# A change to a kernel

A Trainium2 kernel in raw Bass. Each change is traced through the code before it is run; then its result is given, and at the end why.

## The inputs

From the reference program:

~~~python
kernel_name = 'mk_xattn_seq_d2_seqx_r4_e37ab4'
~~~

The reference program's inputs, by name, type and shape:

~~~text
x: float32 [32, 128, 512]
ctx_2048: float32 [32, 128, 512]
mask_Bx1xSxS2_ff0: float32 [32, 1, 128, 128]
L0_xattn_w_qk: float32 [128, 128]
L0_xattn_w_v: float32 [128, 128]
L0_xattn_b_v: float32 [128]
L0_xattn_w_t: float32 [128, 128]
L0_xattn_b_t: float32 [128]
L1_xattn_Wq: float32 [512, 512]
L1_xattn_bq: float32 [512]
L1_xattn_Wk: float32 [512, 128]
L1_xattn_bk: float32 [128]
L1_xattn_Wv: float32 [512, 128]
L1_xattn_bv: float32 [128]
L1_xattn_Wo: float32 [512, 512]
L1_xattn_bo: float32 [512]
L1_xattn_gamma: float32 [512]
L1_xattn_beta: float32 [512]
~~~

## The kernel

This version passes the check below. Parts that the changes do not touch are left out, as marked.

~~~python
from contextlib import ExitStack
import numpy as np
import concourse.bass as bass
from concourse import mybir
F32 = mybir.dt.float32
F32R = mybir.dt.float32r
I32 = mybir.dt.int32
ALU = mybir.AluOpType
ACT = mybir.ActivationFunctionType
AX = mybir.AxisListType
P = 128
B = 32
PAIRS = B // 2
N = 512
KC = N // P
KV = 8
G = 4
HD = 16
# ... lines 19 to 22 left out
A0 = P + 2
# ... lines 24 to 69 stand in the diff
        def sb(name, shape, dt=F32):
            return es.enter_context(nc.sbuf_tensor(name, shape, dt))
        def ps(name, shape):
            return es.enter_context(nc.psum_tensor(name, shape, F32))
# ... lines 74 to 80 stand in the diff
        per_n, ln_eps, quarter, minus_half, three_halves = (
            cst[:, c:c + 1].broadcast_to([P, 2]) for c in range(C_LN, C_ALL))
        ident_r = sb("ident_r", [P, P], F32R)
        cols = sb("cols", [P, G + 3])
        bq_raw, bk_s, bv_s, b0_s = cols[:, 0:G], cols[:, G:G + 1], cols[:, G + 1:G + 2], cols[:, G + 2:G + 3]
        gram_h = sb("gram_h", [P, P], F32R)
        gram_l = sb("gram_l", [P, P], F32R)
        cw_h = sb("cw_h", [P, CW], F32R)
        cw_l = sb("cw_l", [P, CW], F32R)
        cb_s = sb("cb_s", [P, X0])
        att = sb("att", [P, 2, KC, N])
        setup = att[:].rearrange("p a b n -> p (a b n)")
        cw_s = setup[:, 4 * N:4 * N + CW]
        wqk_s, wv_s, wt_s, wtT_s = (setup[:, 5 * N + n * P:5 * N + (n + 1) * P] for n in range(4))
# ... lines 95 to 107 left out
        flag_col = sb("flag_col", [P, 2])
        flag_i = sb("flag_i", [1, 1], I32)
        xs = sb("xs", [P, 2, N])
        ys = sb("ys", [P, 2, N])
# ... lines 112 to 116 left out
        zh = sb("zh", [P, 2, N], F32R)
        zl = sb("zl", [P, 2, N], F32R)
        ta = sb("ta", [P, 2, KC, CW])
        negmax = sb("negmax", [P, 2, KC])
# ... lines 121 to 124 left out
        x2 = sb("x2", [P, KC, 2, P])
        x2h = sb("x2h", [P, KC, 2, P], F32R)
        x2l = sb("x2l", [P, KC, 2, P], F32R)
        eth, etl = x2h, x2l
        kh = sb("kh", [P, 2, P], F32R)
        kl = sb("kl", [P, 2, P], F32R)
        kph = sb("kph", [P, 2, 2, P], F32R)
        kpl = sb("kpl", [P, 2, 2, P], F32R)
        qstack = sb("qstack", [P, KV // 2, 2, G, P], F32R)
        kstack = sb("kstack", [P, 2, KV, P], F32R)
        vts = sb("vts", [P, 2, P])
        v2 = sb("v2", [P, 2, KV, 2 * HD])
        qh = sb("qh", [P, 2, G, P], F32R)
        ql = sb("ql", [P, 2, G, P], F32R)
        maxima = sb("maxima", [P, 2, KV // 2, 2, 2 * G])
# ... lines 140 to 145 stand in the diff
        res, outb = late[:, 0], late[:, 1]
        at = sb("at", [P, N])
        ath = sb("ath", [P, G, P], F32R)
        atl = sb("atl", [P, G, P], F32R)
        bns = sb("bns", [P, 2, 6])
# ... lines 151 to 168 stand in the diff
        x_in = es.enter_context(nc.semaphore("x_in"))
        y_in = es.enter_context(nc.semaphore("y_in"))
        mask_in = es.enter_context(nc.semaphore("mask_in"))
        qstack_in = [es.enter_context(nc.semaphore(f"qstack_in{p}")) for p in range(KV // 2)]
        maxrow_in = [es.enter_context(nc.semaphore(f"maxrow_in{p}")) for p in range(KV // 2)]
# ... lines 174 to 183 left out
        setup_pe = es.enter_context(nc.semaphore("setup_pe"))
        setup_dve = es.enter_context(nc.semaphore("setup_dve"))
# ... lines 186 to 191 left out
        wo_ready = es.enter_context(nc.semaphore("wo_ready"))
        mask_sums_done = es.enter_context(nc.semaphore("mask_sums_done"))
        flag_marks = es.enter_context(nc.semaphore("flag_marks"))
# ... lines 195 to 201 stand in the diff
                return
            eng.wait_ge(sem[name], value)
        RELEASE = {}
# ... lines 205 to 211 stand in the diff
                RELEASE[f"tva{j}{k}"] = ("ta_raw", 4 * j + k, 1)
# ... lines 213 to 229 stand in the diff
            _, prev, back = plan[name]
# ... lines 231 to 242 stand in the diff
            def load_x(pair):
                sp.dma_start(xs[:], x[bass.ts(pair, 2)].rearrange("b c n -> c b n")).then_inc(x_in, 16)
# ... lines 245 to 331 left out
            for j in range(2):
# ... lines 333 to 340 stand in the diff
                wait(pool, "tva_ps", i - 1, 4 * j + 3)
                nc.gpsimd.tensor_tensor(xh[:, j], xs[:, j], one_col, ALU.mult).then_inc(sem["xh_done"], 1)
# ... lines 343 to 402 left out
            def newton_root(q):
# ... lines 404 to 409 left out
                half, t, dev, shift = nv[:, 1], nv[:, 4], nv[:, 5], nv[:, 7]
                wait(pool, "ln_guess", q, 0)
                for old, new in ((yi[:].bitcast(F32), nv[:, 2]), (nv[:, 2], nv[:, 3]), (nv[:, 3], nv[:, 6])):
                    link(op(t, old, old, ALU.mult))
                    link(op(dev, t, half, ALU.mult))
# ... lines 415 to 421 stand in the diff
                    split_x(i + 1, 0)
# ... lines 423 to 437 left out
                if s3 and (s1 or s2):
                    scale_shift(i - 2, 1)
# ... lines 440 to 448 stand in the diff
            for j in range(2):
# ... lines 450 to 461 left out
        @block.tensor
# ... lines 463 to 487 stand in the diff
                mm(o[:, 0:X0], a, cw_l[:, 0:X0], start=False, stop=True).then_inc(sem["tva_ps"], 1)
            def energy(i, plan, j, n):
                name = f"en{j}{n}"
                if n == 0:
# ... lines 492 to 498 stand in the diff
                mm(o, b, zh[:, j], start=False, stop=True).then_inc(sem["en_ps"], 1)
            def attend(i, plan, j, h):
                name = f"b{j}{h}"
                if h == 0:
                    wait(pe, "tv_done", i, j)
# ... lines 504 to 510 stand in the diff
            def ctx_transpose(i, plan, j):
                name = f"et{j}"
                if j == 0:
# ... lines 514 to 543 stand in the diff
                    last = mm(o, wq_l[:, k, g], x2h[:, k], start=False, stop=k == KC - 1)
                last.then_inc(sem["q_ps"], 1)
            def residual_transpose(q, plan, i, j):
                name = f"r{j}"
# ... lines 548 to 554 stand in the diff
                if g == 0:
                    wait(pe, "kb_done", q, 0)
                for j in range(2):
                    for p in range(KV // 2):
                        name = f"mx{g}{p}"
# ... lines 560 to 615 stand in the diff
                    last = mm(o, atl[:, g], wo_h[:, g], start=False, stop=g == G - 1)
                last.then_inc(sem["wo_ps"], 1)
            def iteration(i, plan, s0, s1, s2, masked):
# ... lines 619 to 660 left out
                    energy(i, plan, 1, 3)
# ... lines 662 to 669 stand in the diff
                    attend(i, plan, 0, 0)
                    attend(i, plan, 0, 1)
                if s2:
                    for kv in range(4, KV):
                        scores(q, plan, i, 1, kv, masked)
                if s0:
                    z_project(i, plan, 0)
# ... lines 677 to 687 stand in the diff
                    out_project(q, plan, i, 1)
            iteration(-1, START, True, False, False, False)
# ... lines 690 to 697 stand in the diff
            def rest(masked):
                if masked:
# ... lines 700 to 716 left out
        def _(act):
            ident_f, copy_f, exp_f = ACT.Identity, ACT.Copy, ACT.Exp
# ... lines 719 to 756 stand in the diff
                                         ).then_inc(sem["v2_done"], 1)
            def x2_high(i, j):
                wait(act, "x2_done", i, j)
                wait(act, "v_ps", i, 0)
                nc.scalar.activation(x2h[:, :, j], x2[:, :, j], copy_f).then_inc(sem["x2h_done"], 1)
# ... lines 762 to 781 stand in the diff
                nc.scalar.activation(ath[:], at[:].rearrange("p (g l) -> p g l", g=G), copy_f
                                     ).then_inc(sem["ath_done"], 1)
# ... lines 784 to 789 left out
                                     ).then_inc(sem["nrm_done"], 1)
# ... lines 791 to 802 left out
            def iteration(i, plan, s0, s1, s2, s3, setup=False):
# ... lines 804 to 845 left out
                    exp_energy(i, plan, 1, 3)
# ... lines 847 to 857 stand in the diff
                    z_high(i, plan, 0)
                    z_high(i, plan, 1)
                if s1:
# ... lines 861 to 866 left out
# ... lines 867 to 873 stand in the diff
            iteration(2, FULL, True, True, True, True)
            with act.Fori(3, PAIRS - 1) as i:
                iteration(i, FULL, True, True, True, True)
# ... lines 877 to 880 left out
        def _(dve):
            tt, stt, cp = nc.vector.tensor_tensor, nc.vector.scalar_tensor_tensor, nc.vector.tensor_copy
            nc.vector.memset(cw_s[:, ONE:A0], 0.0)
# ... lines 884 to 899 stand in the diff
            tt(cw_l[:], cw_s, cw_h[:].bitcast(F32), ALU.subtract).then_inc(cw_ready, 1)
# ... lines 901 to 916 left out
            def setup_flag_marks():
                dve.wait_ge(mask_sums_done, 2)
# ... lines 919 to 934 stand in the diff
                wait(dve, "tv_done", i - 1, j)
                nc.vector.reciprocal(rowinv[:, j], rowsum[:, j]).then_inc(sem["rowinv_done"], 1)
            def layer0_out(i, plan, j):
# ... lines 938 to 944 stand in the diff
                nc.vector.reciprocal(colinv[:, j], colneg[:, j]).then_inc(sem["colinv_done"], 1)
                wait(dve, "colinv_done", i, j)
                for m in range(KC):
                    stt(ta[:, j, m, A0:A0 + P], att_v[:, m, 0:P], colinv[:, j, m:m + 1], ta[:, j, m, A0:A0 + P],
                        ALU.mult, ALU.add).then_inc(sem["pre_done"], 1)
                wait(dve, "pre_done", i, 4 * j + 3)
                wait(dve, "x2l_done", i - 1, j)
# ... lines 952 to 982 stand in the diff
                wait(dve, "m_ps", q - 1, 0)
# ... lines 984 to 986 left out
                red(high, heads.unsqueeze(3), AX.X, ALU.max).then_inc(sem["mrow_done"], 1)
                wait(dve, "mrow_done", q, 0)
                red(minus_high, high.bitcast(F32).unsqueeze(3), AX.X, ALU.max, negate=True).then_inc(sem["mrow_done"], 1)
                wait(dve, "mrow_done", q, 1)
                with nc.allow_low_precision(reason="two addends whose difference is rounded once, as the low part"):
                    red(low, maxima[:].rearrange("x t p j m -> x (p j) m t"), AX.X, ALU.add).then_inc(sem["mrow_done"], 1)
# ... lines 993 to 1017 stand in the diff
                nc.vector.bn_stats(bns[:, j], res[:, j]).then_inc(sem["bns_done"], 1)
# ... lines 1019 to 1022 left out
            def finish_last_rows():
# ... lines 1024 to 1029 left out
                tt(outb[:, 1], outb[:, 1], gamma_b[:], ALU.mult).then_inc(last_rows, 1)
                dve.wait_ge(last_rows, 2)
# ... lines 1032 to 1039 stand in the diff
                if s2:
# ... lines 1041 to 1073 left out
                if s1:
# ... lines 1075 to 1077 left out
                    energy_max(i, plan, 1, 2)
# ... lines 1079 to 1090 stand in the diff
                if setup:
                    setup_query_weights()
                    setup_flag_marks()
# ... lines 1094 to 1102 stand in the diff
            setup_kv_weights()
            iteration(0, START, FIRST, True, True, False, False, setup=True)
# ... lines 1105 to 1113 left out
def shape_constants():
    c = np.zeros((P, C_ALL), np.float32)
    c[:, C_ID:C_ID + P] = np.eye(P)
# ... lines 1117 to 1126 stand in the diff
            c[pair * MROWS + row, C_GMASK + g] = 1.0
            c[3 * 32 + row, C_MODD + 2 * j + odd] = 1.0
# ... lines 1129 to 1136 left out
    wo = np.asarray(L1_xattn_Wo).reshape(KV, G, HD, N).transpose(1, 0, 2, 3).reshape(N, N)
# ... lines 1138 to 1152 left out
~~~

## The check

Each version is built for the chip and then run in the instruction-level simulator with its race detector on. The run must end, and the outputs must be finite and agree with the reference within bounds. A version can fail by a data race, a semaphore race, a deadlock, NaN or inf, wrong values, a read of memory that it has not written, or a refusal by the build. The simulator fills memory that was never written with NaN and refuses most reads of bytes that still belong to an earlier tile.

## Change 1, to the kernel above

~~~diff
--- before.py
+++ after.py
@@ -24,46 +24,33 @@
 X0 = A0 + P
 CW = X0 + P
 BW = P + 2
+SWAP_HALVES = [(lane + HD) % (2 * HD) for lane in range(2 * HD)]
 MROWS = 2 * 2 * G * 2
 C_ID = 0
 C_KVMASK = C_ID + P
 C_ONES = C_KVMASK + KV
-C_GMASK = C_ONES + 2 * 2 * HD
+C_GMASK = C_ONES + 1
 C_ODD = C_GMASK + G
 C_MODD = C_ODD + 2
 C_LN = C_MODD + 4
 LN_CONSTANTS = (1.0 / N, LN_EPS, 0.25, -0.5, 1.5)
 C_ALL = C_LN + len(LN_CONSTANTS)
-GEN_USES = (
-    [(f"q{g}", 2) for g in range(G)]
-    + [("et0", 1), ("et1", 1), ("r0", 2), ("m", 2), ("mpad", 2), ("r1", 2)]
-    + [("k", 1), ("v", 1)]
-    + [("z0", 0), ("z1", 0), ("wo0", 2), ("vt0", 1), ("vt1", 1), ("wo1", 2)]
+GEN_USES = ()
+WIDE_USES = (
+    [("tva00", 1), ("tva01", 1), ("tva02", 1), ("tva03", 1), ("q0", 2), ("q1", 2), ("en00", 1), ("mx00", 2), ("mx01", 2), ("mx02", 2), ("mx03", 2), ("q2", 2), ("en01", 1), ("mx10", 2), ("mx11", 2), ("mx12", 2), ("mx13", 2), ("q3", 2), ("en02", 1), ("tva10", 1), ("tva11", 1), ("mx20", 2), ("mx21", 2), ("mx22", 2), ("mx23", 2), ("tva12", 1), ("tva13", 1), ("et0", 1), ("et1", 1), ("mx30", 2), ("mx31", 2), ("mx32", 2), ("mx33", 2), ("r0", 2), ("en03", 1), ("en10", 1), ("m", 2), ("r1", 2), ("k", 1), ("v", 1), ("en11", 1), ("en12", 1), ("en13", 1), ("st00", 2), ("st01", 2), ("st02", 2), ("st03", 2), ("st04", 2), ("st05", 2), ("st06", 2), ("st07", 2), ("o00", 2), ("o01", 2), ("st10", 2), ("st11", 2), ("st12", 2), ("st13", 2), ("b00", 1), ("b01", 1), ("st14", 2), ("st15", 2), ("st16", 2), ("st17", 2), ("z0", 0), ("z1", 0), ("wo0", 2), ("o10", 2), ("o11", 2), ("vt", 1), ("b10", 1), ("b11", 1), ("wo1", 2)]
 )
-WIDE_USES = (
-    [(f"tva0{k}", 1) for k in range(KC)]
-    + [("en00", 1)] + [(f"mx0{p}", 2) for p in range(4)] + [("en01", 1)] + [(f"mx1{p}", 2) for p in range(4)]
-    + [("en02", 1)] + [("tva10", 1), ("tva11", 1)] + [(f"mx2{p}", 2) for p in range(4)]
-    + [("tva12", 1), ("tva13", 1)] + [(f"mx3{p}", 2) for p in range(4)]
-    + [("en03", 1), ("en10", 1), ("en11", 1), ("en12", 1), ("en13", 1)]
-    + [(f"st0{kv}", 2) for kv in range(8)]
-    + [(f"st1{kv}", 2) for kv in range(4)] + [("b00", 1), ("b01", 1)]
-    + [(f"st1{kv}", 2) for kv in range(4, KV)] + [("b10", 1), ("b11", 1)]
-)
-GEN_SLOTS, WIDE_SLOTS = 2, 4
-def ring(uses, slots, stages, stages_before):
-    now = [n for n, s in uses if s in stages]
-    before = [n for n, s in uses if s in stages_before]
-    assert len(now) % slots == 0 and len(before) % slots == 0
+GEN_SLOTS, WIDE_SLOTS = 0, 8
+def ring(uses, first, slots, stages, past):
+    at, held = past
+    held = {bank: (name, back + 1) for bank, (name, back) in held.items()}
     plan = {}
-    for at, name in enumerate(now):
-        if at >= slots:
-            plan[name] = (at % slots, now[at - slots], 0)
-        elif before:
-            plan[name] = (at % slots, before[len(before) - slots + at], 1)
-        else:
-            plan[name] = (at % slots, None, 0)
-    return plan
+    for name, stage in uses:
+        if stage in stages:
+            bank = first + at
+            plan[name] = (bank, *held.get(bank, (None, 0)))
+            held[bank] = (name, 0)
+            at = (at + 1) % slots
+    return plan, (at, held)
 def build_xattn(nc, x, ctx, mask, w_qk, w_v, w_t, b_t, Wq, Wk, Wv, Wo, bo, gamma, beta, columns, consts, out):
     es = ExitStack()
     with es:
@@ -74,7 +61,7 @@
         cst = sb("cst", [P, C_ALL])
         ident = cst[:, C_ID:C_ID + P]
         kvmask = cst[:, C_KVMASK:C_KVMASK + KV]
-        ones_eo = cst[:, C_ONES:C_ONES + 4 * HD].rearrange("p (o c) -> p o c", o=2)
+        ones = cst[:, C_ONES:C_ONES + 1]
         gmask = cst[:, C_GMASK:C_GMASK + G]
         parity = cst[:, C_ODD:C_ODD + 2]
         row_heads = cst[96:96 + MROWS, C_MODD:C_MODD + 4]
@@ -140,6 +127,7 @@
         mrow = sb("mrow", [P, KV // 2, 2, 2, 2 * G], F32R)
         mrep = sb("mrep", [P, G, P], F32R)
         prob = sb("prob", [P, KV, G * P])
+        sides = sb("sides", [P, 2, G * P])
         stage_o = prob[:, 0:G]
         stage_kv = x2[:].rearrange("p a j l -> p (a j l)").rearrange("p (w k c) -> p w k c", w=2, k=KC)
         all_masks = prob[:].rearrange("p k n -> p (k n)")
@@ -151,18 +139,15 @@
         mv = sb("mv", [P, 2, 2])
         nv = sb("nv", [P, 8, 2])
         yi = sb("yi", [P, 2], I32)
-        wide = ps("wide", [P, WIDE_SLOTS, N])
-        gen = ps("gen", [P, GEN_SLOTS, N])
-        den = ps("den", [P, N])
-        outt = ps("outt", [P, N])
+        banks = ps("banks", [P, GEN_SLOTS + WIDE_SLOTS, N])
         SEMS = dict(
             xh_done=2, x_split=2, yh_done=2, y_split=2, kb_done=1, kp_done=1, ta_done=4, tv_done=2, xrb_done=2, gam_done=2, out_ready=2, ln_var=6, ln_step=13,
-            z_ps=2, tva_ps=8, et_ps=2, k_ps=1, v_ps=1, vt_ps=2, en_ps=8, b_ps=4,
-            q_ps=4, r_ps=2, mx_ps=16, m_ps=1, st_ps=16, den_ps=2, o_ps=2, wo_ps=2,
+            z_ps=2, tva_ps=8, et_ps=2, k_ps=1, v_ps=1, vt_ps=1, en_ps=8, b_ps=4,
+            q_ps=4, r_ps=2, mx_ps=16, m_ps=1, st_ps=16, o_ps=4, wo_ps=2,
             zh_done=2, exp_done=8, ta_raw=8, eth_done=2, kh_done=1, vts_done=1, v2_done=4, x2h_done=2,
-            qh_done=4, xr_done=2, prob_done=16, ath_done=2, nrm_done=2,
+            qh_done=4, xr_done=2, prob_done=16, side_done=4, ath_done=2, nrm_done=2,
             zl_done=2, negmax_done=8, rowinv_done=2, colneg_done=2, colinv_done=2, pre_done=8,
-            x2_done=2, x2l_done=2, etl_done=2, kl_done=1, ql_done=4, max_done=16, mrow_done=3, mrep_done=1, dinv_done=2,
+            x2_done=2, x2l_done=2, etl_done=2, kl_done=1, ql_done=4, max_done=16, mrow_done=3, mrep_done=1, den_done=2, swap_done=2, dinv_done=2, val_done=2,
             at_done=2, atl_done=2, res_done=2, bns_done=2, ln_sums=1, ln_guess=1,
         )
         sem = {k: es.enter_context(nc.semaphore(k)) for k in SEMS}
@@ -195,7 +180,7 @@
         flag_ps = es.enter_context(nc.semaphore("flag_ps"))
         last_rows = es.enter_context(nc.semaphore("last_rows"))
         flag_ready = es.enter_context(nc.semaphore("flag_ready"))
-        zeros_ready = es.enter_context(nc.semaphore("zeros_ready"))
+        v2_ones = es.enter_context(nc.semaphore("v2_ones"))
         def wait(eng, name, pair, n):
             value = pair * SEMS[name] + (n + 1)
             if isinstance(value, int) and value <= 0:
@@ -205,7 +190,6 @@
         for j in range(2):
             RELEASE[f"z{j}"] = ("zl_done", j, 0)
             RELEASE[f"et{j}"] = ("etl_done", j, 1)
-            RELEASE[f"vt{j}"] = ("v2_done", 2 * j + 1, 1)
             RELEASE[f"r{j}"] = ("xr_done", j, 2)
             RELEASE[f"wo{j}"] = ("res_done", j, 2)
             for k in range(4):
@@ -213,17 +197,22 @@
                 RELEASE[f"en{j}{k}"] = ("exp_done", 4 * j + k, 1)
             for h in range(2):
                 RELEASE[f"b{j}{h}"] = ("pre_done", 4 * j + 2 * h + 1, 1)
+            for odd in range(2):
+                RELEASE[f"o{j}{odd}"] = ("val_done", j, 2)
             for kv in range(KV):
                 RELEASE[f"st{j}{kv}"] = ("prob_done", 8 * j + kv, 2)
         for g in range(G):
             RELEASE[f"q{g}"] = ("ql_done", g, 2)
             for p in range(KV // 2):
                 RELEASE[f"mx{g}{p}"] = ("max_done", 4 * g + p, 2)
-        RELEASE["m"] = RELEASE["mpad"] = ("mrep_done", 0, 2)
+        RELEASE["m"] = ("mrep_done", 0, 2)
+        RELEASE["vt"] = ("v2_done", 3, 1)
         RELEASE["k"] = ("kl_done", 0, 1)
         RELEASE["v"] = ("vts_done", 0, 1)
-        def plans(stages, before):
-            return {**ring(GEN_USES, GEN_SLOTS, stages, before), **ring(WIDE_USES, WIDE_SLOTS, stages, before)}
+        def plans(stages, past):
+            gen, gen_past = ring(GEN_USES, 0, GEN_SLOTS, stages, past[0])
+            wide, wide_past = ring(WIDE_USES, GEN_SLOTS, WIDE_SLOTS, stages, past[1])
+            return {**gen, **wide}, (gen_past, wide_past)
         def slot(plan, name):
             return plan[name][0]
         def wait_slot(eng, plan, name, i):
@@ -231,12 +220,13 @@
             if prev is not None:
                 signal, n, stage = RELEASE[prev]
                 wait(eng, signal, i - back + 1 - stage, n)
-        START = plans((0,), ())
-        FIRST = plans((0, 1), (0,))
-        SECOND = plans((0, 1, 2), (0, 1))
-        FULL = plans((0, 1, 2), (0, 1, 2))
-        NEXT_TO_LAST = plans((1, 2), (0, 1, 2))
-        LAST = plans((2,), (1, 2))
+        START, past = plans((0,), ((0, {}), (0, {})))
+        FIRST, past = plans((0, 1), past)
+        SECOND, past = plans((0, 1, 2), past)
+        FULL, full_past = plans((0, 1, 2), past)
+        assert [p[0] for p in full_past] == [p[0] for p in past]
+        NEXT_TO_LAST, past = plans((1, 2), full_past)
+        LAST, past = plans((2,), past)
         block = es.enter_context(nc.Block())
         @block.sync
         def _(sp):
@@ -333,8 +323,8 @@
                 sp.wait_ge(out_sem[j], 16 * PAIRS)
         @block.gpsimd
         def _(pool):
-            one_col = ones_eo[:, 0, 0:1].broadcast_to([P, N])
-            nc.gpsimd.memset(v2[:], 0.0).then_inc(zeros_ready, 1)
+            one_col = ones.broadcast_to([P, N])
+            nc.gpsimd.memset(v2[:], 1.0).then_inc(v2_ones, 1)
             def split_x(i, j):
                 if j == 0:
                     pool.wait_ge(x_in, i * 16 + 16)
@@ -415,7 +405,18 @@
                     link(op(t, dev, three_halves, ALU.add))
                     link(op(new, t, old, ALU.mult))
                 link(op(shift, shift, nv[:, 6], ALU.mult))
+            def x2_low(i, j):
+                wait(pool, "x2h_done", i, j)
+                wait(pool, "v_ps", i, 0)
+                nc.gpsimd.tensor_tensor(x2l[:, :, j], x2[:, :, j], x2h[:, :, j].bitcast(F32), ALU.subtract).then_inc(sem["x2l_done"], 1)
+            def at_low(q, j):
+                wait(pool, "ath_done", q, j)
+                wait(pool, "wo_ps", q, j - 1)
+                nc.gpsimd.tensor_tensor(atl[:], at[:].rearrange("p (g l) -> p g l", g=G), ath[:].bitcast(F32), ALU.subtract
+                   ).then_inc(sem["atl_done"], 1)
             def iteration(i, s1, s2, s3, split_next):
+                if s2:
+                    x2_low(i - 1, 1)
                 if s3:
                     variance(i - 2)
                 if split_next:
@@ -440,9 +441,15 @@
                 if s1:
                     scale_values(i, 1)
                     spread_k(i)
+                if s2:
+                    at_low(i - 1, 0)
+                if s1:
+                    x2_low(i, 0)
                 if split_next:
                     split_y(i + 1, 0)
                     split_y(i + 1, 1)
+                if s2:
+                    at_low(i - 1, 1)
             pool.wait_ge(cst_in, 16)
             for j in range(2):
                 split_x(0, j)
@@ -463,25 +470,25 @@
         def _(pe):
             mm = nc.tensor.matmul
             pe.wait_ge(wqk_in, 16)
-            mm(gen[:, 0, 0:P], wqk_s, wqk_s, start=True, stop=True)
+            mm(banks[:, 0, 0:P], wqk_s, wqk_s, start=True, stop=True)
             pe.wait_ge(w0_in, 16 * 4)
             pe.wait_ge(cst_in, 16)
-            nc.tensor.transpose(den[:, 0:P], wt_s, ident).then_inc(setup_pe, 1)
+            nc.tensor.transpose(banks[:, 4, 0:P], wt_s, ident).then_inc(setup_pe, 1)
             pe.wait_ge(setup_dve, 2)
-            mm(wide[:, 0, 0:P], wv_s, wtT_s, start=True, stop=True)
-            mm(outt[:, 0:P], b0_s.broadcast_to([P, P]), wtT_s, start=True, stop=True).then_inc(setup_pe, 1)
+            mm(banks[:, 5, 0:P], wv_s, wtT_s, start=True, stop=True)
+            mm(banks[:, 6, 0:P], b0_s.broadcast_to([P, P]), wtT_s, start=True, stop=True).then_inc(setup_pe, 1)
             pe.wait_ge(setup_dve, 3)
             def z_project(i, plan, j):
                 wait(pe, "x_split", i + 1, j)
                 wait_slot(pe, plan, f"z{j}", i)
-                o = gen[:, slot(plan, f"z{j}")]
+                o = banks[:, slot(plan, f"z{j}")]
                 mm(o, gram_h[:], xh[:, j], start=True, stop=False)
                 mm(o, gram_h[:], xl[:, j], start=False, stop=False)
                 mm(o, gram_l[:], xh[:, j], start=False, stop=True).then_inc(sem["z_ps"], 1)
             def tva_project(i, plan, j, k):
                 name = f"tva{j}{k}"
                 wait_slot(pe, plan, name, i)
-                o = wide[:, slot(plan, name)]
+                o = banks[:, slot(plan, name)]
                 a, b = xh[:, j, bass.ts(k, P)], xl[:, j, bass.ts(k, P)]
                 mm(o[:, 0:CW], a, cw_h[:], start=True, stop=False)
                 mm(o[:, 0:CW], b, cw_h[:], start=False, stop=False)
@@ -492,7 +499,7 @@
                     wait(pe, "zl_done", i, j)
                     wait(pe, "y_split", i, j)
                 wait_slot(pe, plan, name, i)
-                o = wide[:, slot(plan, name)]
+                o = banks[:, slot(plan, name)]
                 a, b = yh[:, j, bass.ts(n, P)], yl[:, j, bass.ts(n, P)]
                 mm(o, a, zh[:, j], start=True, stop=False)
                 mm(o, a, zl[:, j], start=False, stop=False)
@@ -504,7 +511,7 @@
                 wait_slot(pe, plan, name, i)
                 for half in range(2):
                     m = 2 * h + half
-                    o = wide[:, slot(plan, name), half * 256:half * 256 + BW]
+                    o = banks[:, slot(plan, name), half * 256:half * 256 + BW]
                     for n in range(KC):
                         last = mm(o, att[:, j, n, bass.ts(m, P)], ta[:, j, n, 0:BW], start=n == 0, stop=n == KC - 1)
                 last.then_inc(sem["b_ps"], 1)
@@ -514,30 +521,31 @@
                     pe.wait_ge(y_in, i * 16 + 16)
                 wait_slot(pe, plan, name, i)
                 for k in range(KC):
-                    last = nc.tensor.transpose(gen[:, slot(plan, name), bass.ts(k, P)], ys[:, j, bass.ts(k, P)], ident)
+                    last = nc.tensor.transpose(banks[:, slot(plan, name), bass.ts(k, P)], ys[:, j, bass.ts(k, P)], ident)
                 last.then_inc(sem["et_ps"], 1)
             def kv_project(i, plan, name, n, done):
                 if isinstance(i, int) and i == 0:
                     pe.wait_ge(wkv_ready, 1)
                 wait(pe, "etl_done", i, 1)
                 wait_slot(pe, plan, name, i)
-                o = gen[:, slot(plan, name), 0:2 * P]
+                o = banks[:, slot(plan, name), 0:2 * P]
                 for k in range(KC):
                     mm(o, wkv_h[:, n, k], eth[:, k], start=k == 0, stop=False)
                     mm(o, wkv_h[:, n, k], etl[:, k], start=False, stop=False)
                     last = mm(o, wkv_l[:, n, k], eth[:, k], start=False, stop=k == KC - 1)
                 last.then_inc(sem[done], 1)
-            def v_transpose(i, plan, j):
-                name = f"vt{j}"
+            def v_transpose(i, plan):
                 wait(pe, "vts_done", i, 0)
-                wait_slot(pe, plan, name, i)
-                nc.tensor.transpose(gen[:, slot(plan, name), 0:P], vts[:, j], ident).then_inc(sem["vt_ps"], 1)
+                wait_slot(pe, plan, "vt", i)
+                for j in range(2):
+                    last = nc.tensor.transpose(banks[:, slot(plan, "vt"), bass.ts(j, P)], vts[:, j], ident)
+                last.then_inc(sem["vt_ps"], 1)
             def q_project(q, plan, i, g):
                 name = f"q{g}"
                 if g == 0:
                     wait(pe, "x2l_done", q, 1)
                 wait_slot(pe, plan, name, i)
-                o = gen[:, slot(plan, name), 0:2 * P]
+                o = banks[:, slot(plan, name), 0:2 * P]
                 for k in range(KC):
                     mm(o, wq_h[:, k, g], x2h[:, k], start=k == 0, stop=False)
                     mm(o, wq_h[:, k, g], x2l[:, k], start=False, stop=False)
@@ -548,7 +556,7 @@
                 wait(pe, "x2_done", q, j)
                 wait_slot(pe, plan, name, i)
                 for k in range(KC):
-                    last = nc.tensor.transpose(gen[:, slot(plan, name), bass.ts(k, P)], x2[:, k, j], ident)
+                    last = nc.tensor.transpose(banks[:, slot(plan, name), bass.ts(k, P)], x2[:, k, j], ident)
                 last.then_inc(sem["r_ps"], 1)
             def max_scores(q, plan, i, g, masked):
                 wait(pe, "ql_done", q, g)
@@ -560,56 +568,52 @@
                         if j == 0:
                             wait_slot(pe, plan, name, i)
                         rows = slice(32 * p, 32 * p + 32)
-                        last = mm(wide[:, slot(plan, name), 2 * P * j:2 * P * (j + 1)], qh[rows, j, g], kph[rows, j],
+                        last = mm(banks[:, slot(plan, name), 2 * P * j:2 * P * (j + 1)], qh[rows, j, g], kph[rows, j],
                                   start=True, stop=not masked)
                         if j == 1 and not masked:
                             last.then_inc(sem["mx_ps"], 1)
                 if masked:
                     for p in range(KV // 2):
                         for j in range(2):
-                            last = mm(wide[:, slot(plan, f"mx{g}{p}"), 2 * P * j:2 * P * (j + 1)], ident,
+                            last = mm(banks[:, slot(plan, f"mx{g}{p}"), 2 * P * j:2 * P * (j + 1)], ident,
                                       mk[:, j].unsqueeze(1).broadcast_to([P, 2, P]), start=False, stop=True)
                         last.then_inc(sem["mx_ps"], 1)
             def max_spread(q, plan, i):
                 wait(pe, "mrow_done", q, 2)
                 wait_slot(pe, plan, "m", i)
-                wait_slot(pe, plan, "mpad", i)
-                mm(gen[:, slot(plan, "m")], mrow[:].rearrange("x p j t m -> x (p j t m)"),
+                mm(banks[:, slot(plan, "m")], mrow[:].rearrange("x p j t m -> x (p j t m)"),
                    ident_r[:].unsqueeze(1).broadcast_to([P, G, P]), start=True, stop=True).then_inc(sem["m_ps"], 1)
             def scores(q, plan, i, j, kv, masked):
                 name = f"st{j}{kv}"
                 if j == 0 and kv == 0:
                     pe.wait_ge(kstack_in, (q + 1) * 16 * 3 * (KV // 2))
-                if j == 0 and kv % 2 == 0:
-                    pe.wait_ge(qstack_in[kv // 2], (q + 1) * 16 * 3)
-                    pe.wait_ge(maxrow_in[kv // 2], (q + 1) * 16)
+                odd, p = kv // 4, kv % 4
+                if j == 0 and odd == 0:
+                    pe.wait_ge(qstack_in[p], (q + 1) * 16 * 3)
+                    pe.wait_ge(maxrow_in[p], (q + 1) * 16)
                 wait_slot(pe, plan, name, i)
-                o = wide[:, slot(plan, name)]
-                last = mm(o, kstack[:, j, kv], qstack[:, kv // 2, j], start=True, stop=not masked)
+                o = banks[:, slot(plan, name)]
+                last = mm(o, kstack[:, j, 2 * p + odd], qstack[:, p, j], start=True, stop=not masked)
                 if masked:
                     last = mm(o, mk[:, j], ident.unsqueeze(1).broadcast_to([P, G, P]), start=False, stop=True)
                 last.then_inc(sem["st_ps"], 1)
-            def weigh(q, j, dst, operand, done):
-                wait(pe, "prob_done", q, 8 * j + 7)
-                wait(pe, "at_done", q, j - 1)
-                for odd in range(2):
-                    for p in range(KV // 2):
-                        last = mm(dst[32 * p:32 * p + 32, :], operand(2 * p + odd, odd), prob[:, 2 * p + odd],
-                                  start=odd == 0, stop=odd == 1, tile_position=(0, 32 * p))
-                last.then_inc(sem[done], 1)
-            def denominators(q, j):
-                weigh(q, j, den, lambda kv, odd: ones_eo[:, odd], "den_ps")
-            def values(q, j):
-                if j == 0:
+            def values(q, plan, i, j, odd):
+                name = f"o{j}{odd}"
+                if j == 0 and odd == 0:
                     wait(pe, "v2_done", q, 3)
-                weigh(q, j, outt, lambda kv, odd: v2[:, j, kv], "o_ps")
+                wait(pe, "prob_done", q, 8 * j + 4 * odd + 3)
+                wait_slot(pe, plan, name, i)
+                for p in range(KV // 2):
+                    last = mm(banks[32 * p:32 * p + 32, slot(plan, name)], v2[:, j, 2 * p + odd], prob[:, 2 * p + odd],
+                              start=True, stop=True, tile_position=(0, 32 * p))
+                last.then_inc(sem["o_ps"], 1)
             def out_project(q, plan, i, j):
                 name = f"wo{j}"
                 if isinstance(i, int) and i == 1 and j == 0:
                     pe.wait_ge(wo_ready, 1)
                 wait(pe, "atl_done", q, j)
                 wait_slot(pe, plan, name, i)
-                o = gen[:, slot(plan, name)]
+                o = banks[:, slot(plan, name)]
                 for g in range(G):
                     mm(o, ath[:, g], wo_h[:, g], start=g == 0, stop=False)
                     mm(o, ath[:, g], wo_l[:, g], start=False, stop=False)
@@ -662,8 +666,8 @@
                 if s2:
                     for kv in range(KV):
                         scores(q, plan, i, 0, kv, masked)
-                    denominators(q, 0)
-                    values(q, 0)
+                    values(q, plan, i, 0, 0)
+                    values(q, plan, i, 0, 1)
                     for kv in range(4):
                         scores(q, plan, i, 1, kv, masked)
                 if s1:
@@ -677,11 +681,10 @@
                     z_project(i, plan, 1)
                 if s2:
                     out_project(q, plan, i, 0)
-                    denominators(q, 1)
-                    values(q, 1)
-                if s1:
-                    v_transpose(i, plan, 0)
-                    v_transpose(i, plan, 1)
+                    values(q, plan, i, 1, 0)
+                    values(q, plan, i, 1, 1)
+                if s1:
+                    v_transpose(i, plan)
                     attend(i, plan, 1, 0)
                     attend(i, plan, 1, 1)
                 if s2:
@@ -690,8 +693,10 @@
             pe.wait_ge(cw_ready, 1)
             iteration(0, FIRST, True, True, False, False)
             pe.wait_ge(flag_marks, 1)
-            mm(den[0:1, 0:1], flag_col[:, 0:1], ones_eo[:, 0, 0:1], start=True, stop=False)
-            mm(den[0:1, 0:1], flag_col[:, 1:2], ones_eo[:, 0, 0:1], start=False, stop=True).then_inc(flag_ps, 1)
+            wait_slot(pe, SECOND, WIDE_USES[0][0], 1)
+            flag = banks[0:1, slot(SECOND, WIDE_USES[0][0]), 0:1]
+            mm(flag, flag_col[:, 0:1], ones[:, 0:1], start=True, stop=False)
+            mm(flag, flag_col[:, 1:2], ones[:, 0:1], start=False, stop=True).then_inc(flag_ps, 1)
             pe.wait_ge(wq_ready, 1)
             pe.wait_ge(flag_ready, 1)
             any_mask = pe.value_load(flag_i[0:1, 0:1], min_val=0, max_val=1)
@@ -719,38 +724,38 @@
             def z_high(i, plan, j):
                 wait(act, "z_ps", i + 1, j)
                 wait(act, "en_ps", i, 4 * j + 3)
-                nc.scalar.activation(zh[:, j], gen[:, slot(plan, f"z{j}")], copy_f).then_inc(sem["zh_done"], 1)
+                nc.scalar.activation(zh[:, j], banks[:, slot(plan, f"z{j}")], copy_f).then_inc(sem["zh_done"], 1)
             def exp_energy(i, plan, j, n):
                 wait(act, "negmax_done", i, 4 * j + n)
                 wait(act, "b_ps", i - 1, 2 * j + 1)
-                nc.scalar.activation(att[:, j, n], wide[:, slot(plan, f"en{j}{n}")], exp_f,
+                nc.scalar.activation(att[:, j, n], banks[:, slot(plan, f"en{j}{n}")], exp_f,
                                      bias=negmax[:, j, n:n + 1], accum_out=rowsum[:, j, n:n + 1]
                                      ).then_inc(sem["exp_done"], 1)
             def tva_raw(i, plan, j, k):
                 wait(act, "tva_ps", i, 4 * j + k)
                 wait(act, "b_ps", i - 1, 2 * j + 1)
                 wait(act, "x2_done", i - 1, j)
-                nc.scalar.activation(ta[:, j, k], wide[:, slot(plan, f"tva{j}{k}"), 0:CW], copy_f
+                nc.scalar.activation(ta[:, j, k], banks[:, slot(plan, f"tva{j}{k}"), 0:CW], copy_f
                                      ).then_inc(sem["ta_raw"], 1)
             def ctx_high(i, plan, j):
                 wait(act, "et_ps", i, j)
                 wait(act, "q_ps", i - 1, 3)
-                nc.scalar.activation(eth[:, :, j], gen[:, slot(plan, f"et{j}")].rearrange("p (k s) -> p k s", k=KC),
+                nc.scalar.activation(eth[:, :, j], banks[:, slot(plan, f"et{j}")].rearrange("p (k s) -> p k s", k=KC),
                                      copy_f).then_inc(sem["eth_done"], 1)
             def k_high(i, plan):
                 wait(act, "k_ps", i, 0)
                 wait(act, "kb_done", i - 1, 0)
-                nc.scalar.activation(kh[:], gen[:, slot(plan, "k"), 0:2 * P].rearrange("p (j s) -> p j s", j=2),
+                nc.scalar.activation(kh[:], banks[:, slot(plan, "k"), 0:2 * P].rearrange("p (j s) -> p j s", j=2),
                                      ident_f, bias=bk_s).then_inc(sem["kh_done"], 1)
             def v_biased(i, plan):
                 wait(act, "v_ps", i, 0)
-                wait(act, "vt_ps", i - 1, 1)
-                nc.scalar.activation(vts[:], gen[:, slot(plan, "v"), 0:2 * P].rearrange("p (j s) -> p j s", j=2),
+                wait(act, "vt_ps", i - 1, 0)
+                nc.scalar.activation(vts[:], banks[:, slot(plan, "v"), 0:2 * P].rearrange("p (j s) -> p j s", j=2),
                                      ident_f, bias=bv_s).then_inc(sem["vts_done"], 1)
             def v_place(i, plan, j):
-                wait(act, "vt_ps", i, j)
-                wait(act, "o_ps", i - 1, 1)
-                src = gen[:, slot(plan, f"vt{j}"), 0:P].rearrange("p (k o d) -> p k o d", o=2, d=HD)
+                wait(act, "vt_ps", i, 0)
+                wait(act, "o_ps", i - 1, 3)
+                src = banks[:, slot(plan, "vt"), bass.ts(j, P)].rearrange("p (k o d) -> p k o d", o=2, d=HD)
                 dst = v2[:, j].rearrange("p (k o) c -> p k o c", o=2)
                 for odd in range(2):
                     nc.scalar.activation(dst[:, :, odd, HD * odd:HD * odd + HD], src[:, :, odd], copy_f
@@ -762,20 +767,31 @@
             def q_high(q, plan, g):
                 wait(act, "q_ps", q, g)
                 wait(act, "st_ps", q - 1, 15)
-                nc.scalar.activation(qh[:, :, g], gen[:, slot(plan, f"q{g}"), 0:2 * P].rearrange("p (j l) -> p j l", j=2),
+                nc.scalar.activation(qh[:, :, g], banks[:, slot(plan, f"q{g}"), 0:2 * P].rearrange("p (j l) -> p j l", j=2),
                                      ident_f, bias=bq_s[:, g:g + 1]).then_inc(sem["qh_done"], 1)
             def residual(q, plan, j):
                 wait(act, "r_ps", q, j)
                 wait(act, "nrm_done", q - 1, j)
-                nc.scalar.activation(res[:, j], gen[:, slot(plan, f"r{j}")], copy_f).then_inc(sem["xr_done"], 1)
+                nc.scalar.activation(res[:, j], banks[:, slot(plan, f"r{j}")], copy_f).then_inc(sem["xr_done"], 1)
             def exp_scores(q, plan, j, kv):
                 wait(act, "st_ps", q, 8 * j + kv)
-                if kv == 0:
-                    wait(act, "o_ps", q, j - 1)
+                odd, p = kv // 4, kv % 4
+                if p == 0:
+                    wait(act, "o_ps", q, 2 * (j - 1) + odd)
                     if isinstance(q, int) and q == 0 and j == 0:
                         act.wait_ge(wo_ready, 1)
-                nc.scalar.activation(prob[:, kv], wide[:, slot(plan, f"st{j}{kv}")], exp_f
+                nc.scalar.activation(prob[:, 2 * p + odd], banks[:, slot(plan, f"st{j}{kv}")], exp_f
                                      ).then_inc(sem["prob_done"], 1)
+            def keep_denominators(q, plan, j):
+                wait(act, "o_ps", q, 2 * j)
+                wait(act, "at_done", q, j - 1)
+                nc.scalar.activation(sides[:, 0], banks[:, slot(plan, f"o{j}0")], ident_f, scale=parity[:, 1:2]
+                                     ).then_inc(sem["side_done"], 1)
+            def keep_values(q, plan, j):
+                wait(act, "o_ps", q, 2 * j + 1)
+                wait(act, "at_done", q, j - 1)
+                nc.scalar.activation(sides[:, 1], banks[:, slot(plan, f"o{j}1")], ident_f, scale=parity[:, 1:2]
+                                     ).then_inc(sem["side_done"], 1)
             def at_high(q, j):
                 wait(act, "at_done", q, j)
                 wait(act, "wo_ps", q, j - 1)
@@ -847,11 +863,15 @@
                 if s2:
                     for kv in range(KV):
                         exp_scores(q, plan, 0, kv)
+                    keep_denominators(q, plan, 0)
+                    keep_values(q, plan, 0)
                     for kv in range(4):
                         exp_scores(q, plan, 1, kv)
                     at_high(q, 0)
                     for kv in range(4, KV):
                         exp_scores(q, plan, 1, kv)
+                    keep_denominators(q, plan, 1)
+                    keep_values(q, plan, 1)
                 if s1:
                     x2_high(i, 0)
                 if s0:
@@ -867,7 +887,7 @@
                 if s2:
                     at_high(q, 1)
             act.wait_ge(w0_in, 16 * 4)
-            act.wait_ge(zeros_ready, 1)
+            act.wait_ge(v2_ones, 1)
             iteration(-1, START, True, False, False, False)
             iteration(0, FIRST, True, True, False, False, setup=True)
             iteration(1, SECOND, True, True, True, False)
@@ -884,16 +904,16 @@
             nc.vector.memset(cb_s[:, ONE:ONE + 1], 1.0)
             nc.vector.memset(cb_s[:, ONE + 1:ONE + 2], 0.0)
             dve.wait_ge(setup_pe, 1)
-            cp(gram_h[:], gen[:, 0, 0:P]).then_inc(setup_dve, 1)
-            cp(wtT_s, den[:, 0:P]).then_inc(setup_dve, 1)
+            cp(gram_h[:], banks[:, 0, 0:P]).then_inc(setup_dve, 1)
+            cp(wtT_s, banks[:, 4, 0:P]).then_inc(setup_dve, 1)
             dve.wait_ge(setup_dve, 1)
-            tt(gram_l[:], gen[:, 0, 0:P], gram_h[:].bitcast(F32), ALU.subtract).then_inc(setup_dve, 1)
+            tt(gram_l[:], banks[:, 0, 0:P], gram_h[:].bitcast(F32), ALU.subtract).then_inc(setup_dve, 1)
             dve.wait_ge(cst_in, 16)
             cp(cw_s[:, X0:CW], ident)
-            cp(cw_s[:, A0:X0], den[:, 0:P])
+            cp(cw_s[:, A0:X0], banks[:, 4, 0:P])
             dve.wait_ge(setup_pe, 2)
-            cp(cb_s[:, 0:P], outt[:, 0:P])
-            cp(cw_s[:, 0:P], wide[:, 0, 0:P]).then_inc(setup_dve, 1)
+            cp(cb_s[:, 0:P], banks[:, 6, 0:P])
+            cp(cw_s[:, 0:P], banks[:, 5, 0:P]).then_inc(setup_dve, 1)
             dve.wait_ge(setup_dve, 4)
             cp(cw_h[:], cw_s).then_inc(setup_dve, 1)
             dve.wait_ge(setup_dve, 5)
@@ -919,16 +939,16 @@
                 nc.vector.tensor_scalar(flag_col[:], mask_sums[:], 0.0, None, ALU.not_equal).then_inc(flag_marks, 1)
             def setup_flag_value():
                 dve.wait_ge(flag_ps, 1)
-                nc.vector.tensor_scalar(flag_i[:], den[0:1, 0:1], 1.0, None, ALU.min).then_inc(flag_ready, 1)
+                nc.vector.tensor_scalar(flag_i[:], banks[0:1, slot(SECOND, WIDE_USES[0][0]), 0:1], 1.0, None, ALU.min).then_inc(flag_ready, 1)
             def z_low(i, plan, j):
                 wait(dve, "zh_done", i + 1, j)
                 wait(dve, "en_ps", i, 4 * j + 3)
-                tt(zl[:, j], gen[:, slot(plan, f"z{j}")], zh[:, j].bitcast(F32), ALU.subtract
+                tt(zl[:, j], banks[:, slot(plan, f"z{j}")], zh[:, j].bitcast(F32), ALU.subtract
                    ).then_inc(sem["zl_done"], 1)
             def energy_max(i, plan, j, n):
                 wait(dve, "en_ps", i, 4 * j + n)
                 wait(dve, "exp_done", i - 1, 4 * j + n)
-                nc.vector.tensor_reduce(negmax[:, j, n:n + 1], wide[:, slot(plan, f"en{j}{n}")],
+                nc.vector.tensor_reduce(negmax[:, j, n:n + 1], banks[:, slot(plan, f"en{j}{n}")],
                                         AX.X, ALU.max, negate=True).then_inc(sem["negmax_done"], 1)
             def row_inverse(i, j):
                 wait(dve, "exp_done", i, 4 * j + 3)
@@ -938,7 +958,7 @@
                 wait(dve, "b_ps", i, 2 * j + 1)
                 first, second = slot(plan, f"b{j}0"), slot(plan, f"b{j}1")
                 assert second == first + 1
-                att_v = wide[:, first:first + 2].rearrange("p a (b c) -> p (a b) c", b=2)
+                att_v = banks[:, first:first + 2].rearrange("p a (b c) -> p (a b) c", b=2)
                 nc.vector.tensor_scalar(colneg[:, j], att_v[:, :, ONE], -1.0, -COL_EPS, ALU.mult, ALU.add
                                         ).then_inc(sem["colneg_done"], 1)
                 wait(dve, "colneg_done", i, j)
@@ -952,31 +972,27 @@
                 wait(dve, "r_ps", i - 1, j)
                 stt(x2[:, :, j], ta[:, j, :, A0:A0 + P], 0.0, ta[:, j, :, X0:CW], ALU.max, ALU.add
                     ).then_inc(sem["x2_done"], 1)
-            def x2_low(i, j):
-                wait(dve, "x2h_done", i, j)
-                wait(dve, "v_ps", i, 0)
-                tt(x2l[:, :, j], x2[:, :, j], x2h[:, :, j].bitcast(F32), ALU.subtract).then_inc(sem["x2l_done"], 1)
             def ctx_low(i, plan, j):
                 wait(dve, "eth_done", i, j)
                 wait(dve, "q_ps", i - 1, 3)
-                tt(etl[:, :, j], gen[:, slot(plan, f"et{j}")].rearrange("p (k s) -> p k s", k=KC),
+                tt(etl[:, :, j], banks[:, slot(plan, f"et{j}")].rearrange("p (k s) -> p k s", k=KC),
                    eth[:, :, j].bitcast(F32), ALU.subtract).then_inc(sem["etl_done"], 1)
             def k_low(i, plan):
                 wait(dve, "kh_done", i, 0)
                 wait(dve, "kp_done", i - 1, 0)
-                stt(kl[:], gen[:, slot(plan, "k"), 0:2 * P].rearrange("p (j s) -> p j s", j=2), bk_s,
+                stt(kl[:], banks[:, slot(plan, "k"), 0:2 * P].rearrange("p (j s) -> p j s", j=2), bk_s,
                     kh[:].bitcast(F32), ALU.add, ALU.subtract).then_inc(sem["kl_done"], 1)
             def q_low(q, plan, g):
                 wait(dve, "qh_done", q, g)
                 wait(dve, "st_ps", q - 1, 15)
-                stt(ql[:, :, g], gen[:, slot(plan, f"q{g}"), 0:2 * P].rearrange("p (j l) -> p j l", j=2),
+                stt(ql[:, :, g], banks[:, slot(plan, f"q{g}"), 0:2 * P].rearrange("p (j l) -> p j l", j=2),
                     bq_s[:, g:g + 1], qh[:, :, g].bitcast(F32), ALU.add, ALU.subtract).then_inc(sem["ql_done"], 1)
             def score_max(q, plan, g, p):
                 wait(dve, "mx_ps", q, 4 * g + p)
                 if g == 0 and p == 0:
                     wait(dve, "mrow_done", q - 1, 2)
                 nc.vector.tensor_reduce(maxima[:, 0, p, :, 2 * g:2 * g + 2],
-                                        wide[:, slot(plan, f"mx{g}{p}")].rearrange("x (j o s) -> x j o s", j=2, o=2),
+                                        banks[:, slot(plan, f"mx{g}{p}")].rearrange("x (j o s) -> x j o s", j=2, o=2),
                                         AX.X, ALU.max, negate=True).then_inc(sem["max_done"], 1)
             def max_split(q):
                 wait(dve, "max_done", q, 15)
@@ -993,25 +1009,29 @@
             def max_rows(q, plan):
                 wait(dve, "m_ps", q, 0)
                 wait(dve, "st_ps", q - 1, 15)
-                tt(mrep[:], gen[:, slot(plan, "m")].rearrange("p (g l) -> p g l", g=G),
+                tt(mrep[:], banks[:, slot(plan, "m")].rearrange("p (g l) -> p g l", g=G),
                    gmask.unsqueeze(2).broadcast_to([P, G, P]), ALU.mult).then_inc(sem["mrep_done"], 1)
+            def join_sides(q, plan, j):
+                even, odd = (banks[:, slot(plan, f"o{j}{o}")] for o in range(2))
+                wait(dve, "side_done", q, 2 * j)
+                wait(dve, "o_ps", q, 2 * j + 1)
+                stt(sides[:, 0], odd, parity[:, 0:1], sides[:, 0], ALU.mult, ALU.add).then_inc(sem["den_done"], 1)
+                wait(dve, "den_done", q, j)
+                wait(dve, "side_done", q, 2 * j + 1)
+                stt(sides[:, 1], even, parity[:, 0:1], sides[:, 1], ALU.mult, ALU.add).then_inc(sem["val_done"], 1)
+                nc.vector.stream_shuffle(sides[:, 0], sides[:, 0], SWAP_HALVES).then_inc(sem["swap_done"], 1)
             def inverse_denominators(q, j):
-                wait(dve, "den_ps", q, j)
-                wait(dve, "atl_done", q + j - 1, 1 - j)
-                nc.vector.reciprocal(at[:], den[:]).then_inc(sem["dinv_done"], 1)
+                wait(dve, "swap_done", q, j)
+                nc.vector.reciprocal(sides[:, 0], sides[:, 0]).then_inc(sem["dinv_done"], 1)
             def weigh_out(q, j):
                 wait(dve, "dinv_done", q, j)
-                wait(dve, "o_ps", q, j)
-                tt(at[:], outt[:], at[:], ALU.mult).then_inc(sem["at_done"], 1)
-            def at_low(q, j):
-                wait(dve, "ath_done", q, j)
-                wait(dve, "wo_ps", q, j - 1)
-                tt(atl[:], at[:].rearrange("p (g l) -> p g l", g=G), ath[:].bitcast(F32), ALU.subtract
-                   ).then_inc(sem["atl_done"], 1)
+                wait(dve, "val_done", q, j)
+                wait(dve, "atl_done", q + j - 1, 1 - j)
+                tt(at[:], sides[:, 1], sides[:, 0], ALU.mult).then_inc(sem["at_done"], 1)
             def residual_add(q, plan, j):
                 wait(dve, "wo_ps", q, j)
                 wait(dve, "xrb_done", q, j)
-                tt(res[:, j], gen[:, slot(plan, f"wo{j}")], res[:, j], ALU.add).then_inc(sem["res_done"], 1)
+                tt(res[:, j], banks[:, slot(plan, f"wo{j}")], res[:, j], ALU.add).then_inc(sem["res_done"], 1)
             def row_statistics(q, j):
                 wait(dve, "res_done", q, j)
                 wait(dve, "ln_var", q - 1, 5)
@@ -1032,8 +1052,6 @@
                 tt(outb[:, 1], outb[:, 1], beta_b[:], ALU.add).then_inc(last_rows, 1)
             def iteration(i, past, plan, s0, s1, s2, s3, setup=False):
                 q = i - 1
-                if s2:
-                    x2_low(q, 1)
                 if s3:
                     residual_add(i - 2, past, 1)
                     row_statistics(i - 2, 1)
@@ -1079,12 +1097,11 @@
                     energy_max(i, plan, 1, 3)
                     row_inverse(i, 1)
                 if s2:
+                    join_sides(q, plan, 0)
                     inverse_denominators(q, 0)
                     weigh_out(q, 0)
-                    at_low(q, 0)
                 if s1:
                     layer0_out(i, plan, 0)
-                    x2_low(i, 0)
                 if s0:
                     z_low(i, plan, 0)
                     z_low(i, plan, 1)
@@ -1094,9 +1111,9 @@
                 if s2:
                     residual_add(q, plan, 0)
                     row_statistics(q, 0)
+                    join_sides(q, plan, 1)
                     inverse_denominators(q, 1)
                     weigh_out(q, 1)
-                    at_low(q, 1)
                 if s1:
                     layer0_out(i, plan, 1)
             iteration(-1, None, START, True, False, False, False)
@@ -1117,10 +1134,7 @@
     for k in range(KV):
         c[HD * k:HD * (k + 1), C_KVMASK + k] = 1.0
         c[HD * k:HD * (k + 1), C_ODD + k % 2] = 1.0
-    ones = c[:, C_ONES:C_ONES + 4 * HD].reshape(P, 2, 2 * HD)
-    ones[:, 0, :HD] = 1.0
-    ones[:, 1, HD:] = 1.0
-    c[:, C_ONES:C_ONES + 4 * HD] = ones.reshape(P, -1)
+    c[:, C_ONES] = 1.0
     for pair in range(KV // 2):
         for row in range(MROWS):
             j, g, odd = row // (4 * G), row // 2 % G, row % 2
~~~

### Trace

1. The hunks in order.
- Constants: `SWAP_HALVES` is new, the `C_ONES` block shrinks to one column, and `GEN_USES` is empty. `WIDE_USES` is one list, with `GEN_SLOTS, WIDE_SLOTS = 0, 8`. `ring` carries its position and holders.
- `sides` [P, 2, 512] fp32 is new. One PSUM tensor `banks` replaces `wide`, `gen`, `den`, `outt`.
- `SEMS`: `den_ps` goes; `side_done`, `den_done`, `swap_done`, `val_done` come; `o_ps=4`, `vt_ps=1`.
- `v2_ones` replaces `zeros_ready`; RELEASE gains `o{j}{odd}`.
- Pool: memset of `v2` to 1.0; takes over `x2_low` and `at_low`.
- PE: setup in banks 0, 4, 5, 6; one `vt`; new head order; `values` per parity; the flag in a ring bank.
- ACT: `keep_denominators`, `keep_values`, new `exp_scores` waits.
- DVE: `join_sides`, the shuffle, the reciprocal and multiply on `sides`.
- Host: one column of ones.

2. Does the ring close? Stage 0 has 2 uses, stage 1 has 8+8+2+1+1+1+4 = 25, stage 2 has 4+16+2+1+16+4+2 = 45. That is 72 = 9*8. START ends at 2, FIRST at 29 mod 8 = 5, SECOND at 5, FULL at 5, so the assertion on positions holds. With no gen uses, `% slots` by zero is never evaluated. Eight 2 KiB banks fill PSUM exactly.

3. Does `assert second == first + 1` survive? FIRST puts b00, b01 in 6, 7 and b10, b11 in 3, 4. SECOND and FULL have b00 at list index 57, bank (5+57)%8 = 6, then 7; b10 at index 69 is bank 2, then 3. NEXT_TO_LAST drops z0 and z1, so b10, b11 are 0, 1. It holds.

4. Setup banks. START takes banks 0 and 1. Bank 0 is last read by `gram_l`, the third `setup_dve` increment, and PE has `pe.wait_ge(setup_dve, 3)`. FIRST reaches banks 4, 5, 6 after `cw_ready`, downstream of their copies. The flag uses tva00's bank, 5 in SECOND; its previous holder is FIRST's en13, so `wait_slot` waits for its exp. The later tva00 write follows `pe.wait_ge(flag_ready, 1)`. Ordered.

5. The arithmetic. `v2` of an even head has values in columns 0-15 and ones in 16-31; an odd head has them swapped. The even bank therefore holds values in rows 0-15 of each quadrant and its denominators in rows 16-31; the odd bank the reverse. `parity[:, 0]` marks rows 0-15 and `parity[:, 1]` rows 16-31, from `C_ODD + k % 2`. After the joins, `sides[:, 0]` has odd denominators above even ones, and the shuffle by 16 puts each beside its values. `sides[:, 1]` has even values, then odd. The result is right.

6. Head order and `prob`. `scores` uses kv as (odd, p) = (kv//4, kv%4) with `kstack[:, j, 2 * p + odd]`; all four `qstack_in` and `maxrow_in` waits come with odd 0. `values` waits for `prob_done` 8j+4odd+3, the last of its four heads. The refill at j=1 waits for `o_ps` 4q+odd+1; at j=0 it waits for 4q-1+odd, the third and fourth increments of the previous pair. The old readers are covered.

7. Circular slot waits? st14 (index 59) waits for o00, thus `val_done` of j=0; st15 the same for o01. DVE reaches `join_sides(q, plan, 0)` after the energy work, needing ACT's two keeps, which precede exp of st10. ACT's `at_high(q, 0)` needs `at_done`, which needs no later PE work. wo0 waits for b00's `pre_done`, produced by `layer0_out(i, plan, 0)`; o10 for b01; wo1 for `zl_done`. Pool's `at_low(i - 1, 0)` precedes `x2_low(i, 0)`, whose ACT source stands after `keep_values(q, plan, 1)`; that needs o11, which PE issues after wo0, released by the earlier `at_low`. No cycle appears among printed lines. The first half of PE's iteration is left out, so its agreement with the merged list cannot be confirmed.

8. SBUF reuse. `keep_denominators` and `keep_values` wait for `at_done` of the previous half, and `weigh_out` is the last reader of both sides. `weigh_out` overwrites `at` after the earlier `atl_done`, which itself follows `ath_done`. DVE read-after-write: `den_done` is waited on before the shuffle, `swap_done` before the reciprocal, `dinv_done` and `val_done` before the multiply. This meets the Trainium skill's VectorE warning that a same-engine read-after-write needs a semaphore.

9. Operand legality. Each `scalar_tensor_tensor` in `join_sides` has one PSUM and one SBUF tensor. Pool's moved subtractions touch only SBUF. ACT's `scale=parity[:, 1:2]` is a [P, 1] operand, and cst's arrival is ordered through PE's `cst_in` wait and `o_ps`. The `sides` growth is 4 KiB; the total cannot be formed from the printed lines.

10. Who reads the o banks, and when? ACT issues `keep_denominators` (bank o{j}0), then `keep_values`, reading `banks[:, slot(plan, f"o{j}1")]` after `wait(act, "o_ps", q, 2 * j + 1)`. DVE in `join_sides` does `wait(dve, "side_done", q, 2 * j)` and `wait(dve, "o_ps", q, 2 * j + 1)`, then `stt(sides[:, 0], odd, ...)`, reading the same bank o{j}1. Is the DVE read ordered against `keep_values`? Its completion is `side_done` 2j+1, and DVE waits for that only before the second `stt`. In the other direction, `keep_values` waits only for `o_ps` and the previous half's `at_done`, not for `den_done`.

11. First trip, q=0, j=0. o00 is list index 51, bank (5+51)%8 = 0; o01 is bank 1. PE's second `values` raises `o_ps` to 2. ACT finishes the bank 0 read, `side_done` becomes 1, and ACT starts its bank 1 read across all 128 partitions and 512 columns. At the same value DVE may start its bank 1 read over the same partitions. The two reads are unordered, and `side_done` = 1 starts DVE's as ACT goes on to its own, if DVE is already waiting there. The Trainium skill's PSUM page says two engines on one bank and quadrant collide, ScalarE-read against VectorE-read included, with wrong data for the readers. The second `stt` reads bank 0 after `keep_denominators` is done, so it is safe. The pattern recurs at j=1 and in every pair.

12. Do other banks show this pairing? z, q, k and et have ACT first and DVE after the high part's semaphore; en has DVE first through `negmax_done`; tva, st, v, vt and r are read by ACT only; b, wo, mx and m by DVE only. The o{j}1 bank is the only unordered pair found. RELEASE through `val_done` does cover both readers against PE's next write.

13. Weighing. Arithmetic, ring, buffer reuse and printed deadlock paths hold. What stands is the simultaneous ACT and DVE read of bank o{j}1, with nothing between them. It does not change bytes as a plain memory race would, so the doubt is whether the detector counts read against read. The forecast is a PSUM bank conflict, met at the first half of the first pair.

Verdict before the run: it fails with a data race (chance of passing: 39 in 100).

### Result

The version failed with a data race.

~~~text
PsumBankConflict: PSUM bank conflict (core 0): Activation READ(banks) and the earlier DVE READ(banks) both use PSUM bank 1, partitions 0-31, and nothing orders them: the earlier instruction is DVE instruction #90 and engine Activation is only synchronized with DVE instructions through #88.
Prior Instruction I-5345 : DVE TensorScalarPtr wait:S[o_ps]>=2 out=[dt.float32@sides_set:[[1024, 128], [1, 512]]] in=[dt.float32@banks_set+512:[[4096, 128], [1, 512]], dt.float32@cst_set+141:[[152, 128], [1, 1]], dt.float32@sides_set:[[1024, 128], [1, 512]]] op0=AluOpType.mult reverse0=False op1=AluOpType.add reverse1=False apply_transpose=False is_tensor_scalar_addr=False is_scalar_tensor_tensor=True is_tensor_tensor_scan=False negate_second_output=False  update:S[den_done]++1
Current Instruction I-4433 : ACT Activation wait:S[o_ps]>=2 out=[dt.float32@sides_set+512:[[1024, 128], [1, 512]]] in=[dt.float32@banks_set+512:[[4096, 128], [1, 512]], 0, dt.float32@cst_set+142:[[152, 128], [1, 1]], 0] func=ActivationFunctionType.Identity  update:S[side_done]++1
~~~

## Trying a fix

Steps 10 and 11 found this fault. The message's ACT read is `keep_values`, the DVE read the first `stt` of `join_sides`, both released by `o_ps` >= 2 on bank 1. That `stt` needs `side_done` 2j+1 before it; this wait already stands before the second.

~~~diff
--- before.py
+++ after.py
@@ -1014,9 +1014,8 @@
             def join_sides(q, plan, j):
                 even, odd = (banks[:, slot(plan, f"o{j}{o}")] for o in range(2))
-                wait(dve, "side_done", q, 2 * j)
+                wait(dve, "side_done", q, 2 * j + 1)
                 wait(dve, "o_ps", q, 2 * j + 1)
                 stt(sides[:, 0], odd, parity[:, 0:1], sides[:, 0], ALU.mult, ALU.add).then_inc(sem["den_done"], 1)
                 wait(dve, "den_done", q, j)
-                wait(dve, "side_done", q, 2 * j + 1)
                 stt(sides[:, 1], even, parity[:, 0:1], sides[:, 1], ALU.mult, ALU.add).then_inc(sem["val_done"], 1)
                 nc.vector.stream_shuffle(sides[:, 0], sides[:, 0], SWAP_HALVES).then_inc(sem["swap_done"], 1)
~~~

DVE now reads either head bank only after both ACT keeps, in both halves of every pair. No cycle comes in: `keep_values` needs only `o_ps` and the previous `at_done`, never `den_done`. No space or semaphore total changes. The remaining risk is a second fault behind the first, in the PE order of the left-out lines against `WIDE_USES` or in Pool's moved work; the printed waits cover the latter, so a pass is likely. Chance of passing: 86 in 100.

The patched version passed the check.

The pass confirms the added order and turns up no second fault or deadlock in the simulator; the patched version was not run on a chip. The patch cures the fault and gives up only the colliding overlap. The kept `o_ps` wait is implied. "never `den_done`" holds only for the `den_done` of the same half: in every half after the first, the `at_done` that `keep_values` waits for follows the previous half's `den_done`, without a cycle. Making `keep_values` wait for `den_done` is another place to mend, not run.

## Why change 1 failed

The deciding rule is in the message: two engines that use one bank and quadrant conflict when nothing orders them, two reads included; by the Trainium skill's PSUM page such accesses collide on the chip when they come at the same time. By that page, reads that overlap on trn2 end the run with status 1004 and give the readers mostly wrong data. Before the change VectorE alone read these results: `reciprocal(at[:], den[:])` and `tt(at[:], outt[:], at[:], ALU.mult)`, each from its own PSUM tensor.

The trace in hindsight. Steps 10 and 11 decided it, and they hold: step 10 found the two reads with no wait between them, and step 11 placed them in the first half of the first pair. Recounting gives 2, 25 and 45 uses, ring positions 2, 5, 5, 5, and `b10` in bank 2 under FULL.

The result settles step 13's doubt whether the detector counts read against read: it does. Step 7's absence of a deadlock rested partly on PE's left-out first half. The patched version changes only waits in `join_sides`, so its pass supports that step for the checked run, left-out lines included.

To carry over. When a change makes two engines access one PSUM bank in the same 32-partition quadrant, reads included, check that one access is ordered after the other's completion, by a direct wait or through a chain of waits; a shared wait on the matmul's semaphore orders neither of two reads against the other.
